# A change to a kernel

A Trainium2 kernel in raw Bass. Each change is traced through the code before it is run; then its result is given, and at the end why.

## The inputs

From the reference program:

~~~python
kernel_name = 'mk_adaln_d2_jaxref_r8_f47d68'
~~~

The reference program's inputs, by name, type and shape:

~~~text
L0_attn_x: float32 [8, 512, 128]
L0_attn_w_in: float32 [256, 128]
L0_attn_b_in: float32 [256]
L0_attn_w_out: float32 [128, 128]
L0_attn_b_out: float32 [128]
L0_attn_m_in_w: float32 [512, 128]
L0_attn_conv_w: float32 [256, 1, 4]
L0_attn_conv_b: float32 [256]
L0_attn_xproj_w: float32 [40, 256]
L0_attn_dt_w: float32 [256, 8]
L0_attn_dt_b: float32 [256]
L0_attn_A_log: float32 [256, 16]
L0_attn_Dp: float32 [256]
L0_attn_m_out_w: float32 [128, 256]
L0_ffn_wg: float32 [128, 8]
L0_ffn_W1: float32 [8, 128, 512]
L0_ffn_b1: float32 [8, 512]
L0_ffn_W2: float32 [8, 512, 128]
L0_ffn_b2: float32 [8, 128]
L0_c: float32 [8, 128]
L0_wmod: float32 [128, 768]
L1_attn_W_qkv: float32 [384, 128]
L1_attn_W_o: float32 [128, 128]
L1_ffn_router_weight: float32 [16, 128]
L1_ffn_e_bias: float32 [16]
L1_ffn_gate_w: float32 [16, 64, 128]
L1_ffn_up_w: float32 [16, 64, 128]
L1_ffn_down_w: float32 [16, 128, 64]
L1_ffn_sh_gate_w: float32 [128, 128]
L1_ffn_sh_up_w: float32 [128, 128]
L1_ffn_sh_down_w: float32 [128, 128]
L1_c: float32 [8, 128]
L1_wmod: float32 [128, 768]
~~~

## The kernel

This version passes the check below. Parts that the changes do not touch are left out, as marked.

~~~python
from contextlib import ExitStack
import concourse.bass as bass
from concourse import mybir
F32 = mybir.dt.float32
BF16 = mybir.dt.bfloat16
U32 = mybir.dt.uint32
ALU = mybir.AluOpType
ACT = mybir.ActivationFunctionType
AX = mybir.AxisListType
ds = bass.ds
P = 128
B = 8
T = 512
N = B * T
NT = N // P
NCH = 2
NS = 16
# ... lines 18 to 22 left out
UNITS = 2 * B
HP = P // 2
PAIRS_S = NS // 2
# ... lines 26 to 32 left out
    at, out = 0, {}
# ... lines 34 to 37 left out
OFF1, WIDTH1 = offsets(PACK1)
E0, F0 = 8, 512
CAP = int(N / E0 * 1.25) + 1
SLOTS = E0 * CAP
SLOT_TILES = -(-SLOTS // P)
ROWS = 112
RT = -(-CAP // ROWS)
# ... lines 45 to 59 left out
def layernorm_stage(nc, tag, W, xT, hT, scale, shift, prefetch=None, before=None):
    center = W[:, OFF1["center"][0]:OFF1["center"][1]]
    mean = W[:, OFF1["mean"][0]:OFF1["mean"][0] + 1]
    eps = W[:, OFF1["eps"][0]:OFF1["eps"][1]]
    ident = W[:, OFF1["ident"][0]:OFF1["ident"][1]]
    with ExitStack() as ctx:
        sem = lambda name: ctx.enter_context(nc.semaphore(f"{tag}_{name}"))
        sb = lambda name, w: ctx.enter_context(nc.sbuf_tensor(f"{tag}_{name}", [P, w], F32))
        ps = lambda name, w: [ctx.enter_context(nc.psum_tensor(f"{tag}_{name}{i}", [P, w], F32)) for i in range(2)]
# ... lines 69 to 77 left out
        with nc.Block() as block:
            if prefetch:
                @block.sync
                def _(sp):
# ... lines 82 to 84 left out
            def _(pe):
# ... lines 86 to 114 left out
            def _(act):
                for n in range(B + 4):
# ... lines 117 to 125 left out
                    if 0 <= b < B:
                        act.wait_ge(var_ready, b + 1)
                        nc.scalar.activation(four(sd, b), var[b % 2][:, :], ACT.Sqrt, bias=eps).then_inc(sd_ready, 1)
# ... lines 129 to 133 left out
            def _(dve):
# ... lines 135 to 151 left out
            if before:
                @block.gpsimd
                def _(pool):
                    before.pool(pool)
def dt_weights(W):
    at = OFF1["wmod0"][0] + NCH * T
    return W[:, at:at + NCH * NCH * P].rearrange("p (c m) -> p c m", c=NCH)
def mamba_stage(nc, x, pack1, W, xT, mod, identb, XP, convW, diagD, negA, sel, fold, nsel, c_rows, slots, y_tok):
    w = lambda name: W[:, OFF1[name][0]:OFF1[name][1]]
    with ExitStack() as ctx:
        sb = lambda name, shape, dt=F32: ctx.enter_context(nc.sbuf_tensor(name, shape, dt))
        ps = lambda name, n=1: ctx.enter_context(nc.psum_tensor(name, [P, n * T], F32))
        sem = lambda name: ctx.enter_context(nc.semaphore(name))
        pre = sb("pre", [P, 4 * T])
        UZ = [sb(f"UZ{i}", [P, 4 * T]) for i in range(2)]
        xd = W[0:2 * NS, OFF1["conv_w"][0]:OFF1["conv_w"][0] + T]
# ... lines 168 to 173 left out
        DU = [sb(f"DU{i}", [P, GRP, T]) for i in range(2)]
# ... lines 175 to 184 left out
        B_ready, Y_done, pp_ready, pp_copied, silu_done, softplus_step, dA_ready = (
            sem("B_ready"), sem("Y_done"), sem("pp_ready"), sem("pp_copied"), sem("silu_done"), sem("softplus_step"), sem("dA_ready"))
# ... lines 187 to 189 left out
        c_stored, c_loaded = sem("c_stored"), [sem("c_loaded0"), sem("c_loaded1")]
        dt_loaded, du_loaded = sem("dt_loaded"), sem("du_loaded")
        xtok, xn = (t[:, :, :].rearrange("p a (k d) -> p (a k) d", d=P) for t in (HS, PRS))
        small = DU[1][:, :, :].rearrange("p g t -> p (g t)")
        silu_c = small[:, 0:2 * B]
        gsign, gabs = (small[:, at:at + 4 * B].rearrange("p (l h b) -> p l h b", l=2, h=2) for at in (2 * B, 6 * B))
        mean, ssq, sd, rs = (small[:, at:at + NT] for at in range(128, 128 + 4 * NT, NT))
        xprojT = small[0:104, T:T + NCH * P]
# ... lines 198 to 202 left out
        act_made, mps_ready, mod_step = sem("act_made"), sem("mps_ready"), sem("mod_step")
        xps_ready, xT_ready, stat_step, root_step = sem("xps_ready"), sem("xT_ready"), sem("stat_step"), sem("root_step")
        nps_ready, h_ready, hp_ready, hp_done = sem("nps_ready"), sem("h_ready"), sem("hp_ready"), sem("hp_done")
        dtW_step, parts_made = sem("dtW_step"), sem("parts_made")
        y_cleared = sem("y_cleared")
# ... lines 208 to 214 stand in the diff
            if u is None:
                return FIRST.index(k)
            if isinstance(u, int):
                return first_of(u) + [x for x in ORDER if wanted(u, x, u < UNITS - 1)].index(k)
            return EACH * u + BEFORE + ORDER.index(k)
        def first_of(u):
# ... lines 221 to 230 stand in the diff
            if k == "x" and isinstance(u, int) and u >= UNITS - 4:
                return False
            return more and not (k[0] in "cz" and isinstance(u, int) and u >= UNITS - 2)
        def pe_step(pe, k, u, v, pv):
            step = k[:2] if k != "mout" and u is not None else k
            if k[-1] != "b" and (u is not None or used(u, k) >= 1):
                pe.wait_ge(pp_copied, used(u, step))
            if k == "mout":
                pe.wait_ge(fin_done, u + 1)
                for c in range(NCH):
                    last = nc.tensor.matmul(pp[:, :], w("m_out")[:, c * P:(c + 1) * P], chunk(YZ, c), start=c == 0, stop=c == NCH - 1)
            elif k[0] == "c":
                n, of = int(k[1]), v + 1 if u is not None or k.endswith("+") else v
                for tap in {"a": (0, 1), "b": (2, 3)}.get(k[-1], range(KC)):
                    last = nc.tensor.matmul(pp[:, :], convW[:, tap, n * P:(n + 1) * P], XP[:, ds((of + 1) * XW + tap, T)],
                                            start=tap == 0, stop=tap == KC - 1)
                if k.endswith("a"):
                    return
            elif k[0] == "z":
                n, of = int(k[1]), v + 1 if u is not None or k.endswith("+") else v
                last = nc.tensor.matmul(pp[:, :], w("m_in")[:, (2 + n) * P:(3 + n) * P], XP[:, ds((of + 1) * XW + PAD, T)], start=True, stop=True)
            elif k == "x":
                last = nc.tensor.matmul(pp[:, :], w("w_in")[:, (1 - pv) * P:(2 - pv) * P], XP[:, ds((u + 5 + pv) * XW + PAD, T)], start=True, stop=True)
            elif k == "xp":
                for c in range(NCH):
                    last = nc.tensor.matmul(pp[0:104, :], w("xproj")[:, c * 104:(c + 1) * 104], chunk(UZ[pv], c), start=c == 0, stop=c == NCH - 1)
            elif k[0] == "n":
                rows = slice(0, 32) if k == "n1" else slice(32, 64)
                last = nc.tensor.matmul(pp[0:104, :], nsel[rows, :], ST[pv][rows, :], start=False, stop=True, skip_group_check=True)
            else:
                n = int(k[1])
                if n == 0:
                    pe.wait_ge(silu_done, v + 2 if u is not None else 1)
                for c in range(NCH):
                    last = nc.tensor.matmul(pp[:, :], dtW[:, c, n * P:(n + 1) * P], chunk(UZ[pv], c), start=c == 0, stop=c == NCH - 1)
            last.then_inc(pp_ready, 1)
# ... lines 267 to 273 left out
        def pe_turn(pe, u, p, more):
            for j in range(3, NS + 3):
                if j + 2 < NS:
                    pe_spread(pe, 16 * u + j + 2, j + 2, p, False)
                elif more:
# ... lines 279 to 286 stand in the diff
                    pe.wait_ge(fin_done, u + 1)
                    for c in range(NCH):
                        nc.tensor.matmul(chunk(psY, c), diagD[:, c, :], chunk(UZ[p], c), start=True, stop=False)
                pe.wait_ge(prod_ready, 16 * u + n + 5)
                for h in range(2):
# ... lines 292 to 297 stand in the diff
                act.wait_ge(fin_done, u + 1)
                nc.scalar.activation(UZ[pv][:, :], pre[:, :], ACT.Silu).then_inc(silu_done, 1)
                return
            if k == "silu_u":
                act.wait_ge(pp_copied, used(None, "c1") + 1)
                nc.scalar.activation(UZ[0][:, 0:NCH * T], pre[:, 0:NCH * T], ACT.Silu).then_inc(silu_done, 1)
                return
            if k == "silu_z":
                act.wait_ge(pp_copied, used(None, "z1") + 1)
                nc.scalar.activation(UZ[0][:, NCH * T:], pre[:, NCH * T:], ACT.Silu).then_inc(silu_done, 1)
                return
            if k == "exp":
                act.wait_ge(pp_copied, used(u, "d1") + 1)
                nc.scalar.activation(ab[:, :], ab[:, :], ACT.Exp, scale=-1.0).then_inc(softplus_step, 1)
                return
            if k == "ln":
# ... lines 314 to 316 left out
            act.wait_ge(pp_ready, used(u, k) + 1)
            if k == "mout":
                nc.scalar.copy(XP[:, ds(u * XW + PAD, T)], pp[:, ::-1] if pv else pp[:, :]).then_inc(pp_copied, 1)
            elif k[0] == "c":
                n = int(k[1])
                if u is not None or k.endswith("+"):
                    act.wait_ge(silu_done, v + 2)
                nc.scalar.activation(chunk(pre, n), pp[:, :], ACT.Identity, bias=w("conv_b")[:, n:n + 1]).then_inc(pp_copied, 1)
            elif k[0] == "z":
                if u is not None or k.endswith("+"):
                    act.wait_ge(silu_done, v + 2)
                nc.scalar.activation(chunk(pre, 2 + int(k[1])), pp[:, :], ACT.Identity).then_inc(pp_copied, 1)
            elif k == "x":
                nc.scalar.activation(XP[:, ds((u + 5) * XW + PAD, T)], pp[:, :] if pv else pp[:, ::-1], ACT.Identity,
                                     bias=w("b_in")[:, 1 - pv:2 - pv]).then_inc(pp_copied, 1)
            elif k == "xp":
                if u is not None:
                    act.wait_ge(c_stored, 16 * v)
                nc.scalar.copy(ST[pv][0:32, :], pp[0:32, :])
                nc.scalar.copy(xd[:, :], pp[0:2 * NS, :]).then_inc(pp_copied, 1)
            elif k[0] == "n":
                rows = slice(32, 64) if k == "n1" else slice(64, 96)
                nc.scalar.copy(ST[pv][rows, :], pp[rows, :]).then_inc(pp_copied, 1)
            else:
# ... lines 341 to 345 left out
                nc.scalar.activation(chunk(rl, n), pp[:, :], ACT.Relu, bias=w("dt_b")[:, n:n + 1]).then_inc(pp_copied, 1)
# ... lines 347 to 381 left out
        def dve_scan(dve, g, s, u):
            dve.wait_ge(dA_ready, g + 1)
            dve.wait_ge(prod_ready, g + 1)
            if s in ASIDE:
                dve.wait_ge(x_ready, len(ASIDE) * u + ASIDE.index(s) + 1)
# ... lines 387 to 390 left out
            nc.vector.tensor_tensor_scan(H[s % 4][:, :], decay, x, 0.0, ALU.mult, ALU.add).then_inc(scan_done, 1)
        def dve_turn(dve, u, p, more):
# ... lines 393 to 402 left out
            dve.wait_ge(pp_ready, used(u, "mout") + 1)
# ... lines 404 to 421 left out
        def pool_dt(pool, v, pv):
            pool.wait_ge(softplus_step, 2 * v + 2)
            nc.gpsimd.tensor_tensor(rl[:, :], rl[:, :], ab[:, :], ALU.add).then_inc(dtu_ready, 1)
# ... lines 425 to 427 left out
        def pool_turn(pool, u, p, more):
            for j in range(3, NS + 3):
                if j + 2 in ASIDE:
                    pool_aside(pool, j + 2, u, p)
                if j + 2 - NS in ASIDE and more:
                    pool_aside(pool, j + 2 - NS, u + 1, 1 - p)
                if j < NS:
                    pool_state(pool, 16 * u + j, j, u, p)
                elif more:
                    pool_state(pool, 16 * u + j, j - NS, u + 1, 1 - p)
                if j == 7 and more:
                    pool_dt(pool, u + 1, 1 - p)
                if j == 9 and more:
# ... lines 441 to 445 left out
        def load_b(sp, v, i):
# ... lines 447 to 449 left out
            for r in range(2):
                rows = c_rows[ds(v * 2 * NS + r * PAIRS_S + a, b - a + 1), :][0:b - a + 1:b - a, :].unsqueeze(0)
                sp.dma_start(BS[i][r * HP:(r + 1) * HP, :, :], rows.to_broadcast([HP, 2, T])).then_inc(b_loaded[i], 16)
# ... lines 453 to 462 stand in the diff
                    load_b(sp, v, q)
                sp.wait_ge(prod_ready, 16 * v + 4 * q)
                for r in range(2):
                    rows = c_rows[ds(v * 2 * NS + NS + r * PAIRS_S + 2 * q, 2), :].rearrange("i t -> (i t)").unsqueeze(0)
                    sp.dma_start(CS[q % 2][r * HP:(r + 1) * HP, :, :].rearrange("p i t -> p (i t)"),
                                 rows.to_broadcast([HP, 2 * T])).then_inc(c_loaded[q % 2], 16)
# ... lines 469 to 474 stand in the diff
        half = lambda t, i: t[:, i * T:(i + 1) * T]
        slot = lambda b: XP[:, (2 * b + 2) * XW + PAD:(2 * b + 2) * XW + PAD + T]
        tokens = lambda t, g: t[:, 4 * GROUPS_X[g][0]:4 * GROUPS_X[g][1], :]
        stats = lambda t, g: t[:, 4 * GROUPS_X[g][0]:4 * GROUPS_X[g][1]]
        spread_out = lambda t, g: stats(t, g).unsqueeze(2).to_broadcast([P, 4 * (GROUPS_X[g][1] - GROUPS_X[g][0]), P])
        def pe_x(pe, b):
            for n, (first, _) in enumerate(LOADS_X):
# ... lines 482 to 488 left out
        def pe_mods(pe, first, end):
            for n in range(first, end):
                layer, j = divmod(n, 6)
                last = nc.tensor.matmul((psB if n < 2 else half(X[1], 1))[:, n * B:(n + 1) * B], w(f"wmod{layer}")[:, j * P:(j + 1) * P],
# ... lines 493 to 499 stand in the diff
                pe.wait_ge(h_ready, b - 1)
            for k in range(4):
# ... lines 502 to 509 left out
        def pe_dt(pe, part):
            if part == 0:
                pe.wait_ge(w_loaded[3], 16)
                pe.wait_ge(hp_done, 2)
                for c in range(NCH):
                    last = nc.tensor.transpose(psY[0:104, c * P:(c + 1) * P], w("xproj")[:, c * 104:(c + 1) * 104], w("ident"))
            else:
                pe.wait_ge(dtW_step, 2)
                for c in range(NCH):
                    last = nc.tensor.matmul(psY[:, T + c * NCH * P:T + (c + 1) * NCH * P],
# ... lines 520 to 530 stand in the diff
            if b == 0:
                act.wait_ge(mod_step, 2)
            nc.scalar.activation(slot(b), half(X[1], b % 2), ACT.Identity, scale=mod[:, 0, 1, b:b + 1], bias=mod[:, 0, 0, b:b + 1]).then_inc(h_ready, 1)
# ... lines 534 to 539 left out
        def act_nsel(act):
            pick = w("pick")
            nc.scalar.mul(nsel[:, 0:32], pick[0:64, :], 0.0)
# ... lines 543 to 549 stand in the diff
            wide = 4 * P * (GROUPS_X[g][1] - GROUPS_X[g][0])
            return DAF[:, 0:wide]
        DAF = DA[:, :, :, :].rearrange("p a c t -> p (a c t)")
        squares = lambda g: small_sq(g).rearrange("p (k d) -> p k d", d=P)
        v = nc.vector
        def dve_xT(dve, b):
            dve.wait_ge(xps_ready, b + 1)
            v.tensor_copy(half(xT, b), half(X[0], b % 2)).then_inc(xT_ready, 1)
        def dve_center(dve, g):
            for n, (first, _) in enumerate(LOADS_X):
# ... lines 560 to 568 stand in the diff
            v.tensor_reduce(stats(ssq, g), squares(g), AX.X, ALU.add).then_inc(stat_step, 1)
# ... lines 570 to 576 stand in the diff
            v.tensor_copy(mod[:, :, :, :].rearrange("p l j b -> p (l j b)")[:, 2 * B:], half(X[1], 1)[:, 2 * B:12 * B]).then_inc(mod_step, 1)
            dve.wait_ge(mod_step, 3)
            v.tensor_scalar(scales[:, 0, 1, 1, :], scales[:, 0, 1, 1, :], 1.0, None, ALU.add).then_inc(mod_step, 1)
            v.tensor_scalar(scales[:, 1, :, 1, :], scales[:, 1, :, 1, :], 1.0, None, ALU.add).then_inc(mod_step, 1)
            for layer in range(2):
                gate = scales[:, layer, :, 2, :]
                v.tensor_scalar(gsign[:, layer], gate, 0.0, 2.0, ALU.is_ge, ALU.mult).then_inc(mod_step, 1)
                v.scalar_tensor_tensor(gabs[:, layer], gate, -1.0, gate, ALU.mult, ALU.max).then_inc(mod_step, 1)
            dve.wait_ge(mod_step, 9)
            for layer in range(2):
                v.tensor_scalar(gabs[:, layer], gabs[:, layer], 0.25, None, ALU.max).then_inc(mod_step, 1)
            dve.wait_ge(mod_step, 11)
            for layer in range(2):
                v.scalar_tensor_tensor(scales[:, layer, :, 2, :], gsign[:, layer], -1.0, gabs[:, layer], ALU.add, ALU.mult).then_inc(mod_step, 1)
        with nc.Block() as block:
            @block.sync
            def _(sp):
                def load(n, first, last):
                    sp.dma_start(W[:, first:last], pack1[:, first:last]).then_inc(w_loaded[n], 16)
                def load_x(n):
                    part = slice(4 * LOADS_X[n][0], 4 * LOADS_X[n][1])
                    sp.dma_start(xtok[:, part, :], x.rearrange("(n p) d -> p n d", p=P)[:, part, :]).then_inc(x_loaded[n], 16)
                two, w_in, xproj = OFF1["wmod0"][0] + 2 * P, OFF1["w_in"][0], OFF1["xproj"][0]
                sp.dma_start(W[:, 0:P], pack1[:, 0:P]).then_inc(ident_loaded, 16)
# ... lines 601 to 611 stand in the diff
                        sp.dma_start(negA[r * HP:(r + 1) * HP, g * PAIRS_S:(g + 1) * PAIRS_S],
                                     pack1[g % 2 * HP:(g % 2 + 1) * HP, at:at + PAIRS_S]).then_inc(a_loaded, 16)
                sp.wait_ge(parts_made, 1)
                rows = slots[0:SLOT_TILES * P, :].rearrange("(p n) d -> p (n d)", p=P)
                for at in range(0, WIDE, GRP * T):
                    wide = min(GRP * T, WIDE - at)
                    sp.dma_start(rows[:, at:at + wide], zeros[:, 0:wide]).then_inc(zeroed, 16)
# ... lines 619 to 621 left out
                with sp.Fori(0, B - 2) as i:
# ... lines 623 to 628 left out
            def _(pe):
                pe.sem_inc(Y_done, 6)
                pe.wait_ge(ident_loaded, 16)
                pe_x(pe, 0)
                pe.wait_ge(act_made, 1)
# ... lines 634 to 660 left out
                pe.wait_ge(act_made, 2)
# ... lines 662 to 671 left out
                for s in range(5):
                    pe_spread(pe, s, s, 0, True)
                    if s != 1:
                        pe_step(pe, FIRST[9 + max(0, s - 1)], None, 0, 0)
# ... lines 676 to 678 left out
                with pe.Fori(0, B - 2) as i:
# ... lines 680 to 684 left out
                pe.wait_ge(pp_copied, used(UNITS - 1, "mout") + 1)
# ... lines 686 to 690 left out
            def _(act):
                act.wait_ge(w_loaded[0], 16)
                nc.scalar.activation(silu_c, W[:, OFF1["c0"][0]:OFF1["c1"][1]], ACT.Silu).then_inc(act_made, 1)
                nc.scalar.activation(small[:, 2 * T:2 * T + 1], eps, ACT.Sqrt)
                act_square(act, 0)
                act_deviation(act, 0)
                act.wait_ge(ident_loaded, 16)
                nc.scalar.copy(identb[:, :], w("ident"))
                act_nsel(act)
                act_h(act, 0)
                act.wait_ge(w_loaded[2], 16)
# ... lines 702 to 713 stand in the diff
                act_step(act, "d1", None, 0, 0)
                act_step(act, "exp", None, 0, 0)
                act.wait_ge(a_loaded, 128)
                nc.scalar.activation(negA[:, :], negA[:, :], ACT.Exp).then_inc(act_made, 1)
                act.wait_ge(act_made, 3)
                nc.scalar.mul(negA[:, :], negA[:, :], -1.0).then_inc(act_made, 1)
                act_step(act, "ln", None, 0, 0)
                act_h(act, 3)
                act_step(act, "xp", None, 0, 0)
                act_h(act, 4)
                act_step(act, "n1", None, 0, 0)
                act_h(act, 5)
                act_step(act, "n2", None, 0, 0)
                act_h(act, 6)
                act_step(act, "z0", None, 0, 0)
                act_h(act, 7)
                act_step(act, "z1", None, 0, 0)
                act_inputs(act, 1)
                act.wait_ge(act_made, 4)
# ... lines 733 to 739 left out
                with act.Fori(0, B - 2) as i:
# ... lines 741 to 745 left out
                act.wait_ge(pp_ready, used(UNITS - 1, "mout") + 2)
                nc.scalar.copy(XP[:, UNITS * XW + PAD:UNITS * XW + PAD + T], pp[:, ::-1]).then_inc(pp_copied, 1)
            @block.vector
            def _(dve):
                dve_center(dve, 0)
                dve_xT(dve, 0)
                dve.wait_ge(mps_ready, 1)
                v.tensor_copy(mod[:, 0, 0:2, :].rearrange("p j b -> p (j b)"), psB[:, 0:2 * B]).then_inc(mod_step, 1)
                dve.wait_ge(mod_step, 1)
                v.tensor_scalar(mod[:, 0, 1, :], mod[:, 0, 1, :], 1.0, None, ALU.add).then_inc(mod_step, 1)
# ... lines 756 to 776 stand in the diff
                nc.vector.memset(YZ[:, :], 0.0).then_inc(fin_done, 1)
                dve.sem_inc(scan_done, 2)
                dve.wait_ge(fin_done, 1)
# ... lines 780 to 786 left out
                with dve.Fori(0, B - 2) as i:
# ... lines 788 to 793 left out
            def _(pool):
# ... lines 795 to 802 left out
                nc.gpsimd.tensor_copy(sel[:, :, :].rearrange("k (i r) m -> k i r m", r=2), w("pick")[0:96, 0:NS].rearrange("k (r i) -> k i r", r=2).unsqueeze(3).to_broadcast([96, PAIRS_S, 2, HP])).then_inc(parts_made, 1)
                pool.wait_ge(ident_loaded, 16)
                nc.gpsimd.tensor_tensor(fold[:, :], w("ident")[:, 0:HP], w("ident")[:, HP:P], ALU.add).then_inc(parts_made, 1)
# ... lines 806 to 808 left out
                pool.sem_inc(prod_ready, 4)
# ... lines 810 to 821 left out
class MambaOutputs:
    def __init__(self, nc, ctx, W, XP, xT, gate):
        self.nc, self.W, self.XP, self.xT, self.gate = nc, W, XP, xT, gate
        self.ps = [ctx.enter_context(nc.psum_tensor(f"wo_ps{i}", [P, T], F32)) for i in range(2)]
        self.gated = [ctx.enter_context(nc.sbuf_tensor(f"wo_gated{i}", [P, T], F32)) for i in range(2)]
        sem = lambda name: ctx.enter_context(nc.semaphore(name))
# ... lines 828 to 838 left out
    def dve(self, dve, b):
# ... lines 840 to 842 left out
        self.nc.vector.tensor_scalar(self.gated[b % 2][:, :], self.ps[b % 2][:, :], self.W[:, OFF1["b_out"][0]:OFF1["b_out"][1]],
                                     self.gate(b), ALU.add, ALU.mult).then_inc(self.gated_ready, 1)
    def pool(self, pool):
        for b in range(B):
            pool.wait_ge(self.gated_ready, b + 1)
            x = self.xT[:, b * T:(b + 1) * T]
            self.nc.gpsimd.tensor_tensor(x, x, self.gated[b % 2][:, :], ALU.add).then_inc(self.x_ready, 1)
def route_stage(nc, W, W2, hT, slots, cw, W3, pack3):
    w = lambda name: W2[:, OFF2[name][0]:OFF2[name][1]]
    G = NT // GT
    with ExitStack() as ctx:
        sb = lambda name, shape, dt=F32: ctx.enter_context(nc.sbuf_tensor(name, shape, dt))
        sem = lambda name: ctx.enter_context(nc.semaphore(name))
# ... lines 856 to 863 left out
        ps = lambda name, shape: [ctx.enter_context(nc.psum_tensor(f"{name}{i}", shape, F32)) for i in range(2)]
# ... lines 865 to 871 left out
        with nc.Block() as block:
            @block.sync
            def _(sp):
# ... lines 875 to 877 left out
            def _(pe):
# ... lines 879 to 903 left out
            def _(act):
# ... lines 905 to 911 left out
            def _(dve):
# ... lines 913 to 932 left out
                def place(q):
# ... lines 934 to 941 left out
                    v.tensor_tensor(pos[:, :, :], psPN[p][:, 0, :].rearrange("p (t e) -> p t e", e=E0),
                                    tot[:, :, :].rearrange("p e t -> p t e"), ALU.add).then_inc(counted, 1)
# ... lines 944 to 964 left out
            def _(pool):
# ... lines 966 to 974 left out
def experts_stage(nc, W, W2, slots, y_tok, w1, b1, w2):
# ... lines 976 to 978 left out
    with ExitStack() as ctx:
        sb = lambda name, shape, dt=F32: ctx.enter_context(nc.sbuf_tensor(name, shape, dt))
        sem = lambda name: ctx.enter_context(nc.semaphore(name))
# ... lines 982 to 989 left out
        yt = sb("yt", [P, E0 * RT * P])
        tps = [ctx.enter_context(nc.psum_tensor(f"stp{i}", [P, 4, P], F32)) for i in range(2)]
        psH = [ctx.enter_context(nc.psum_tensor(f"psH{i}", [P, HALF], F32)) for i in range(4)]
        psO = [ctx.enter_context(nc.psum_tensor(f"psO{i}", [P, P], F32)) for i in range(2)]
        s_loaded = [sem(f"s_loaded{i}") for i in range(4)]
        w_loaded = [sem(f"ew_loaded{i}") for i in range(2)]
        tps_ready, sT_ready, H_ready, hs_ready, O_ready, yt_ready = (
            sem("stp_ready"), sem("sT_ready"), sem("H_ready"), sem("hs_ready"), sem("O_ready"), sem("yt_ready"))
# ... lines 998 to 1001 left out
        with nc.Block() as block:
            @block.sync
            def _(sp):
                for i in range(4):
                    sp.dma_start(stok[:, cuts[i]:cuts[i + 1], :], src[:, cuts[i]:cuts[i + 1], :]).then_inc(s_loaded[i], 16)
                with sp.Fori(0, E0 // 2) as i:
                    for q in range(2):
                        e = 2 * i + q
                        sp.wait_ge(O_ready, RT * e + RT)
                        sp.dma_start(W1R[q][:, :], w1[ds(e * P, P), :]).then_inc(w_loaded[q], 16)
                        sp.dma_start(B1R[q][:, :], b1[ds(e * P, P), :]).then_inc(w_loaded[q], 16)
                        sp.dma_start(W2R[q][:, :, :], w2[ds(e * F0, F0), :].rearrange("(c p) d -> p c d", p=P)).then_inc(w_loaded[q], 16)
            @block.tensor
            def _(pe):
                pe.sem_inc(O_ready, 2 * RT)
                pe.sem_inc(H_ready, 8)
                for g, tiles in enumerate(groups):
                    if tiles[0] in cuts:
                        pe.wait_ge(s_loaded[cuts.index(tiles[0])], 16)
                    if g >= 2:
                        pe.wait_ge(sT_ready, g - 1)
                    for k, t in enumerate(tiles):
                        if t in cuts:
                            pe.wait_ge(s_loaded[cuts.index(t)], 16)
# ... lines 1026 to 1028 left out
                with pe.Fori(0, E0 // 2) as i:
                    for q in range(2):
                        pe.wait_ge(w_loaded[q], 48 * i + 48)
                        for n, (at, wide) in enumerate(parts):
                            for f in range(NF):
                                k = 16 * i + 8 * q + 4 * n + f
                                pe.wait_ge(hs_ready, k + 1)
                                nc.tensor.matmul(psH[f][:, 0:wide], W1R[q][:, f * P:(f + 1) * P],
                                                 sT[:, ds((2 * i + q) * CAP + at, wide)], start=True, stop=True).then_inc(H_ready, 1)
                    for q in range(2):
                        pe.wait_ge(hs_ready, 16 * i + 8 * q + 12)
                        for r in range(RT):
                            rows = min(ROWS, CAP - r * ROWS)
                            pe.wait_ge(yt_ready, RT * (2 * i + q) + r + 1)
                            for f in range(NF):
                                last = nc.tensor.matmul(psO[r % 2][0:rows, :], hs[q][:, f, r * ROWS:r * ROWS + rows],
                                                        W2R[q][:, f, :], start=f == 0, stop=f == NF - 1)
# ... lines 1046 to 1056 stand in the diff
                        for n, (at, wide) in enumerate(parts):
                            for f in range(NF):
                                act.wait_ge(H_ready, 16 * i + 8 * q + 4 * n + f + 9)
                                nc.scalar.activation(hs[q][:, f, at:at + wide], psH[f][:, 0:wide], ACT.Gelu,
                                                     bias=B1R[q][:, f:f + 1]).then_inc(hs_ready, 1)
            @block.vector
            def _(dve):
# ... lines 1064 to 1068 left out
                dve.wait_ge(ids_loaded, 16 * E0)
# ... lines 1070 to 1073 left out
                spare = w("overflow")[0:ROWS, :]
                v.tensor_tensor(empty[:, 0:NT], empty[:, 0:NT], spare, ALU.mult).then_inc(id_step, 1)
                v.scalar_tensor_tensor(empty[:, NT:], spare[:, 0:E0 * RT - NT], float(N), empty[:, NT:], ALU.add, ALU.mult).then_inc(id_step, 1)
# ... lines 1077 to 1089 stand in the diff
                for e in range(E0):
                    for r in range(RT):
                        rows = min(ROWS, CAP - r * ROWS)
                        pool.wait_ge(yt_ready, RT * e + r + 1 + 2)
                        nc.gpsimd.indirect_dma_start(y_tok, bass.IndirectOffsetOnAxis(ap=row_at[0:rows, RT * e + r:RT * e + r + 1], axis=0),
                                                     yt[0:rows, (RT * e + r) * P:(RT * e + r + 1) * P], None).then_inc(stored, 16)
                pool.wait_ge(stored, 16 * E0 * RT)
def attention_stage(nc, W, W3, tiles, scratch_q, scratch_k, m_scratch, hT, xT, identb, gate, y_tok, cw, moe_gate, scale, shift):
# ... lines 1098 to 1104 left out
    with ExitStack() as ctx:
        sb = lambda name, shape, dt=F32: ctx.enter_context(nc.sbuf_tensor("a_" + name, shape, dt))
        ps = lambda name: ctx.enter_context(nc.psum_tensor("a_" + name, [P, T], F32))
        sem = lambda name: ctx.enter_context(nc.semaphore("a_" + name))
# ... lines 1109 to 1127 left out
        psO, mb = ps("psO"), ps("mb")
# ... lines 1129 to 1180 left out
        def pe_use(pe, name, n, t2, p1):
# ... lines 1182 to 1191 left out
            elif name[0] == "M":
                rows = mb[:, 0:T // 2].bitcast(BF16)
# ... lines 1194 to 1300 left out
        def act_turn(act, c):
            for slot in SLOTS_T:
# ... lines 1303 to 1306 left out
                if slot == 2 and c.more_m:
                    act.wait_ge(mb_ready, 9 if isinstance(c.t, int) and c.t == 0 else v_used(c.t))
                    nc.scalar.copy(HB[:, :], hT[:, ds((c.t + 1) * T, T)]).then_inc(act_copy, 1)
                if slot in PART_SLOTS and c.more_p:
                    act_part(act, c.t + 2, PART_SLOTS[slot])
                if slot % 2 == 0:
# ... lines 1313 to 1318 left out
                    nc.scalar.copy(OT[(slot // 2 - 1) % 2][:, :], psO[:, :]).then_inc(O_copied, 1)
# ... lines 1320 to 1346 left out
        def dve_use(dve, name, n, t, t2, p1):
# ... lines 1348 to 1365 left out
            elif name[0] == "M":
                half = "AB".index(name[1])
                rows = mb[:, 0:T // 2].bitcast(BF16)
                if not isinstance(t, int) or t >= 0:
                    dve.wait_ge(m_loaded[half], 16 * t + 16)
                v.tensor_copy(MTS[half][:, :], rows[0:24, :]).then_inc(mb_used, 1)
            elif name == "F":
                v.tensor_copy(OF[:, :], mb[:, :]).then_inc(mb_used, 1)
            else:
                x = xT[:, ds(t * T, T)]
                v.scalar_tensor_tensor(x, mb[:, :], gate(t), x, ALU.mult, ALU.add).then_inc(mb_used, 1)
# ... lines 1377 to 1388 left out
        def pool_rope(pool, b, x, step, used):
            q = parts[x]
            if step == 0:
                pool.wait_ge(mb_used, used)
                if x or b > 0:
                    pool.wait_ge(part_step, 4 * b + 2 * x)
                nc.gpsimd.tensor_tensor(QR[:, :], TA[:, :], TB[:, :], ALU.add).then_inc(rope_step, 1)
# ... lines 1396 to 1415 left out
        def send_maxima(sp, b, half, used, pb):
            sp.wait_ge(mb_used, used)
            rows = m_scratch[ds(48 * b + 24 * half, 24), :]
            sp.dma_start(rows, MTS[half][:, :]).then_inc(m_stored[half], 16)
            sp.wait_ge(m_stored[half], 16 * b + 16)
            sp.dma_start(qst[pb][MROW:MROW + 3, half * 8 * T:(half + 1) * 8 * T],
                           rows.rearrange("(s h) t -> s (h t)", s=3)).then_inc(m_loaded[half], 16)
# ... lines 1423 to 1425 left out
        eps = W[:, OFF1["eps"][0]:OFF1["eps"][1]]
# ... lines 1427 to 1459 left out
        def act_square(act, b):
            act.wait_ge(copied, b + 1)
            if b >= 2:
                act.wait_ge(var_ready, b - 1)
            nc.scalar.activation(sq[b % 2][:, :], tile(hT, b), ACT.Square).then_inc(sq_ready, 1)
        def act_deviation(act, b):
            act.wait_ge(var_ready, b + 1)
            nc.scalar.activation(four(sd, b), psO[:, 0:4], ACT.Sqrt, bias=eps).then_inc(sd_ready, 1)
# ... lines 1468 to 1470 left out
        def dve_residual(dve, b):
            dve.wait_ge(gps_ready, b + 1)
            nc.vector.scalar_tensor_tensor(tile(xT, b), psS[0][:, :], moe_gate(b), tile(xT, b), ALU.mult, ALU.add).then_inc(x_ready, 1)
# ... lines 1474 to 1491 left out
        def act_lead(act, n):
            if n + 1 < B:
                act_weights(act, n + 1)
            if n - 1 < B:
                act_square(act, n - 1)
            if n - 2 < B:
                act_deviation(act, n - 2)
            act_shift(act, n - 4)
# ... lines 1500 to 1507 left out
        with nc.Block() as block:
            @block.sync
            def _(sp):
# ... lines 1511 to 1533 left out
            def _(pe):
# ... lines 1535 to 1566 left out
                pe.sem_inc(PV_done, 1)
# ... lines 1568 to 1582 left out
            def _(act):
                nc.scalar.activation(warm[:, :], eps, ACT.Sqrt)
# ... lines 1585 to 1587 left out
                act_square(act, 0)
                act_deviation(act, 0)
                act_square(act, 1)
# ... lines 1591 to 1596 left out
                act_deviation(act, 1)
                act_part(act, 0, 0)
                act_square(act, 2)
# ... lines 1600 to 1603 left out
                act_deviation(act, 2)
                act_part(act, 0, 3)
                act_square(act, 3)
                act_weights(act, 5)
# ... lines 1608 to 1619 stand in the diff
                turns(act, lambda c: act_turn(act, c))
            @block.vector
            def _(dve):
# ... lines 1623 to 1659 left out
            def _(pool):
# ... lines 1661 to 1678 left out
def group_stage(nc, W, W4, hT, xT, gate, c_tok, out):
# ... lines 1680 to 1690 left out
    with ExitStack() as ctx:
        sb = lambda name, shape, dt=F32: ctx.enter_context(nc.sbuf_tensor("g_" + name, shape, dt))
        ps = lambda name: ctx.enter_context(nc.psum_tensor("g_" + name, [P, T], F32))
        sem = lambda name: ctx.enter_context(nc.semaphore("g_" + name))
# ... lines 1695 to 1710 left out
        c_stored, stored = sem("c_stored"), [sem("stored0"), sem("stored1")]
# ... lines 1712 to 1748 left out
        with nc.Block() as block:
            @block.tensor
            def _(pe):
# ... lines 1752 to 1780 left out
            def _(act):
                act_queue(act, "L", 0)
                for i in range(END):
# ... lines 1784 to 1786 left out
                    if i < CHUNKS:
# ... lines 1788 to 1790 left out
                        nc.scalar.activation(SG[i % 2][:, :], psG[i % 2][:, :], ACT.Silu).then_inc(SG_ready, 1)
# ... lines 1792 to 1797 left out
            def _(pool):
# ... lines 1799 to 1803 left out
            def _(dve):
# ... lines 1805 to 1813 left out
                for at, x, y in ((0, g4[:, :, :, 0], g4[:, :, :, 1]), (1, g4[:, :, :, 2], g4[:, :, :, 3]),
# ... lines 1815 to 1817 left out
                    v.tensor_tensor(pair[:, :, :, at], x, y, ALU.add).then_inc(step, 1)
# ... lines 1819 to 1851 left out
                for i in range(EARLY, CHUNKS + LAG + 2):
# ... lines 1853 to 1866 left out
                    if c == FC - 1 and n >= 4:
                        dve.wait_ge(D_done, FC * b + FC)
                        v.scalar_tensor_tensor(batch(xT, b), psY[b % 2][:, :], gate(b), batch(xT, b), ALU.mult, ALU.add).then_inc(x_done, 1)
            @block.sync
            def _(sp):
                o = out.rearrange("(n p) d -> p n d", p=P)
                rows = c_tok.rearrange("(c r) n -> r c n", r=2)
# ... lines 1874 to 1896 left out
def program(nc, ins, out):
    with ExitStack() as ctx:
        sb = lambda name, shape, dt=F32: ctx.enter_context(nc.sbuf_tensor(name, shape, dt))
        W = sb("W", [P, WIDTH1])
# ... lines 1901 to 1905 left out
        slots = nc.dram_tensor("slot_rows", (SLOT_TILES * P + N, ROW), F32).ap()
        y_tok = nc.dram_tensor("y_tok", (SLOT_TILES * P + E0 * RT * P, P), F32).ap()
        c_rows = nc.dram_tensor("c_rows", (UNITS * 2 * NS, T), F32).ap()
        XP = sb("work", [P, (UNITS + 1) * XW])
        hT, W3, tiles, W4 = XP[:, 0:N], XP[:, N:N + WIDTH3], XP[:, N + WIDTH3:N + WIDTH3 + 5 * T], XP[:, N:N + WIDTH4]
        with ExitStack() as mamba:
            msb = lambda name, shape, dt=F32: mamba.enter_context(nc.sbuf_tensor(name, shape, dt))
# ... lines 1913 to 1917 left out
            nsel = msb("nsel", [64, 104], BF16)
# ... lines 1919 to 1928 left out
        c_tok = nc.dram_tensor("c_tok", (E1, N), F32).ap()
        group_stage(nc, W, W4, hT, xT, modv(1, 5), c_tok, out)
def kernel(**inputs):
# ... lines 1932 to 1948 left out
    xp = m["xproj_w"]
# ... lines 1950 to 1995 left out
    ins["slots"] = nc.dram_tensor("slots", (SLOT_TILES * P + N, P), F32).ap()
    ins["scratch_q"] = nc.dram_tensor("scratch_q", (2, 3, 3, P, T), BF16).ap()
    ins["scratch_k"] = nc.dram_tensor("scratch_k", (2, 3, P, T), BF16).ap()
    ins["m_scratch"] = nc.dram_tensor("m_scratch", (B * 48, T), BF16).ap()
# ... lines 2000 to 2004 left out
~~~

## The check

Each version is built for the chip and then run in the instruction-level simulator with its race detector on. The run must end, and the outputs must be finite and agree with the reference within bounds. A version can fail by a data race, a semaphore race, a deadlock, NaN or inf, wrong values, a read of memory that it has not written, or a refusal by the build. The simulator fills memory that was never written with NaN and refuses most reads of bytes that still belong to an earlier tile. The race detector takes semaphore waits and drains, with what follows from them, as order. Queue order serves between TensorE's matmuls and transposes, except in the row-tile case below; on another engine it does not order a compute instruction's write after an earlier compute instruction's read, whatever the distance. It also counts as data races, when nothing orders them, two engines on one PSUM bank and 32-partition quadrant, reads included; two matmuls from different row tiles of one tiling mode into one bank and quadrant; and two Pool instructions in which different Q7 cores both read or both write the same 16 partitions, the cores being counted from each operand's start partition. A wait on an engine's compute instruction covers its earlier compute instructions. Most reads of SBUF or PSUM bytes last written under another tensor's name are refused, padding included.

## Change 1, to the kernel above

~~~diff
--- before.py
+++ after.py
@@ -208,7 +208,7 @@
         chunk = lambda t, c: t[:, c * T:(c + 1) * T]
         both = lambda t: t.rearrange("p (c t) -> p c t", c=NCH)
         ASIDE = (3, 7, 11, 15)
-        ORDER = ("mout", "d0", "d1", "x", "xp", "n1", "n2", "c0", "c1", "z0", "z1")
+        ORDER = ("mout", "d0", "d1", "xp", "n1", "n2", "c0", "c1", "z0", "z1", "x")
         FIRST = ("c0", "c1", "d0", "d1", "xp", "n1", "n2", "z0", "z1", "c0+", "c1+", "z0+", "z1+")
         BEFORE, EACH = len(FIRST), len(ORDER)
         def used(u, k):
@@ -221,10 +221,10 @@
             if isinstance(u, int):
                 return BEFORE + sum(wanted(j, x, j < UNITS - 1) for j in range(u) for x in ORDER)
             return EACH * u + BEFORE
-        PE_AT = {3: ("mout",), 4: ("d0",), 5: ("d1",), 6: ("x",), 8: ("xp",), 10: ("n1",), 11: ("n2",),
-                 12: ("c0a",), 13: ("c0b",), 14: ("c1a",), 15: ("c1b",), 16: ("z0",), 17: ("z1",)}
-        ACT_AT = {3: ("silu", "mout"), 4: ("d0",), 5: ("d1", "exp"), 6: ("ln",), 7: ("x",), 9: ("xp",), 10: ("n1",), 11: ("n2",),
-                  13: ("c0",), 15: ("c1",), 16: ("z0",), 17: ("z1",)}
+        PE_AT = {3: ("mout",), 4: ("d0",), 5: ("d1",), 8: ("xp",), 10: ("n1",), 11: ("n2",),
+                 12: ("c0a",), 13: ("c0b",), 14: ("c1a",), 15: ("c1b",), 16: ("z0",), 17: ("z1",), 18: ("x",)}
+        ACT_AT = {3: ("silu", "mout"), 4: ("d0",), 5: ("d1", "exp"), 6: ("ln",), 9: ("xp",), 10: ("n1",), 11: ("n2",),
+                  13: ("c0",), 15: ("c1",), 16: ("z0",), 17: ("z1",), 18: ("x",)}
         def wanted(u, k, more):
             if k == "mout":
                 return True
@@ -279,8 +279,9 @@
                     if j + 2 == NS:
                         pe.wait_ge(pp_copied, used(u, "n2") + 1)
                     pe_spread(pe, 16 * u + j + 2, j + 2 - NS, 1 - p, False)
-                for k in PE_AT.get(j, ()):
-                    if wanted(u, k, more):
+                steps = [k for k in PE_AT.get(j, ()) if wanted(u, k, more)]
+                for k in steps:
+                    if k != "x":
                         pe_step(pe, k, u, u + 1, 1 - p)
                 n = j - 3
                 if n == 0:
@@ -292,6 +293,8 @@
                     last = nc.tensor.matmul(psY[h * HP:(h + 1) * HP, n % 2 * T:(n % 2 + 1) * T], fold[:, :], chunk(PR[n % 4], h),
                                             start=False, stop=n >= NS - 2)
                 last.then_inc(Y_done, 1)
+                if "x" in steps:
+                    pe_step(pe, "x", u, u + 1, 1 - p)
         def act_step(act, k, u, v, pv):
             if k == "silu":
                 act.wait_ge(pp_copied, first_of(u))
@@ -453,10 +456,14 @@
         def send_c(sp, v, pv, u):
             sp.wait_ge(dtu_ready, 2 * v + 1)
             spread_halves(sp, rl, DT[pv], dt_loaded)
-            sp.wait_ge(pp_copied, used(u, "xp") + 1)
-            sp.dma_start(c_rows[ds(v * 2 * NS, 2 * NS), :], xd[:, :]).then_inc(c_stored, 16)
+            if u is not None:
+                sp.wait_ge(pp_copied, used(u, "xp") + 1)
+                sp.dma_start(c_rows[ds(v * 2 * NS, 2 * NS), :], xd[:, :]).then_inc(c_stored, 16)
             sp.wait_ge(dtu_ready, 2 * v + 2)
             spread_halves(sp, ab, DU[pv], du_loaded)
+            if u is None:
+                sp.wait_ge(pp_copied, used(u, "xp") + 1)
+                sp.dma_start(c_rows[ds(v * 2 * NS, 2 * NS), :], xd[:, :]).then_inc(c_stored, 16)
             sp.wait_ge(c_stored, 16 * v + 16)
             for q in range(4):
                 if q < 2:
@@ -469,6 +476,7 @@
         WIDE = SLOT_TILES * ROW
         ZERO_PARTS = -(-WIDE // (GRP * T))
         GROUPS_X = [(0, 1), (1, 4), (4, B)]
+        CENTERED, SUMMED, NORMAL = (3, 9, 13), (4, 10, 16), (6, 15, 18)
         LOADS_X = [(0, 1), (1, 4), (4, 6), (6, B)]
         eps = W[:, OFF1["eps"][0]:OFF1["eps"][1]]
         scales = mod[:, :, :, :].rearrange("p l (h j) b -> p l h j b", h=2)
@@ -493,7 +501,7 @@
                                         silu_c[:, layer * B:(layer + 1) * B], start=True, stop=True)
             last.then_inc(mps_ready, 1)
         def pe_xn(pe, b):
-            pe.wait_ge(stat_step, 6 + 6 * [b < end for _, end in GROUPS_X].index(True))
+            pe.wait_ge(stat_step, NORMAL[[b < end for _, end in GROUPS_X].index(True)])
             if b == 1:
                 pe.wait_ge(mod_step, 3)
             if b >= 2:
@@ -520,11 +528,11 @@
                                             xprojT[96:104, c * P:(c + 1) * P], w("dt_w")[96:104, :], start=True, stop=True)
             last.then_inc(dtW_step, 1)
         def act_square(act, g):
-            act.wait_ge(stat_step, 6 * g + 3)
+            act.wait_ge(stat_step, CENTERED[g])
             out = small_sq(g)
             nc.scalar.activation(out, tokens(xn, g).rearrange("p k d -> p (k d)"), ACT.Square).then_inc(root_step, 1)
         def act_deviation(act, g):
-            act.wait_ge(stat_step, 6 * g + 4)
+            act.wait_ge(stat_step, SUMMED[g])
             nc.scalar.activation(stats(sd, g), stats(ssq, g), ACT.Sqrt, bias=eps, scale=1.0 / P).then_inc(root_step, 1)
         def act_h(act, b):
             act.wait_ge(nps_ready, b + 1)
@@ -543,7 +551,7 @@
             nc.scalar.mul(nsel[:, 96:104], pick[0:64, 0:8], 0.0)
             nc.scalar.mul(nsel[32:64, 32:64], pick[32:64, :], 0.0)
             nc.scalar.mul(nsel[0:32, 32:64], pick[0:32, :], -1.0)
-            nc.scalar.mul(nsel[:, 64:96], pick[0:64, :], -1.0)
+            nc.scalar.mul(nsel[:, 64:96], pick[0:64, :], -1.0).then_inc(act_made, 1)
         def small_sq(g):
             if g == 0:
                 return YZ[:, 0:T]
@@ -560,9 +568,9 @@
                 if GROUPS_X[g][0] <= first < GROUPS_X[g][1]:
                     dve.wait_ge(x_loaded[n], 16)
             v.tensor_reduce(stats(mean, g), tokens(xtok, g), AX.X, ALU.add).then_inc(stat_step, 1)
-            dve.wait_ge(stat_step, 6 * g + 1)
+            dve.wait_ge(stat_step, CENTERED[g] - 2)
             v.tensor_scalar(stats(mean, g), stats(mean, g), -1.0 / P, None, ALU.mult).then_inc(stat_step, 1)
-            dve.wait_ge(stat_step, 6 * g + 2)
+            dve.wait_ge(stat_step, CENTERED[g] - 1)
             v.tensor_tensor(tokens(xn, g), tokens(xtok, g), spread_out(mean, g), ALU.add).then_inc(stat_step, 1)
         def dve_squares(dve, g):
             dve.wait_ge(root_step, 2 * g + 1)
@@ -570,7 +578,7 @@
         def dve_normal(dve, g):
             dve.wait_ge(root_step, 2 * g + 2)
             v.reciprocal(stats(rs, g), stats(sd, g)).then_inc(stat_step, 1)
-            dve.wait_ge(stat_step, 6 * g + 5)
+            dve.wait_ge(stat_step, NORMAL[g] - 1)
             v.tensor_tensor(tokens(xn, g), tokens(xn, g), spread_out(rs, g), ALU.mult).then_inc(stat_step, 1)
         def dve_mods(dve):
             dve.wait_ge(mps_ready, 2)
@@ -601,11 +609,11 @@
                 load_x(0)
                 load(0, P, two)
                 load(1, two, w_in)
+                load_x(1)
                 load(2, w_in, xproj)
-                load_x(1)
-                load(3, xproj, WIDTH1)
                 load_x(2)
                 load_x(3)
+                load(3, xproj, WIDTH1)
                 for g in range(GRP):
                     for r in range(2):
                         at = OFF1["a_log"][0] + g // 2 * NS + r * PAIRS_S
@@ -702,12 +710,11 @@
                 act_inputs(act, 0)
                 act_square(act, 1)
                 act_deviation(act, 1)
-                nc.scalar.activation(small[:, 2 * T + 1:2 * T + 2], eps, ACT.Silu).then_inc(act_made, 1)
                 act_step(act, "c0", None, 0, 0)
+                act_square(act, 2)
                 act_step(act, "c1", None, 0, 0)
+                act_deviation(act, 2)
                 act_step(act, "silu_u", None, 0, 0)
-                act_square(act, 2)
-                act_deviation(act, 2)
                 act_h(act, 1)
                 act_step(act, "d0", None, 0, 0)
                 act_h(act, 2)
@@ -756,21 +763,19 @@
                 dve_squares(dve, 0)
                 dve_normal(dve, 0)
                 dve_center(dve, 1)
+                dve_mods(dve)
                 dve_xT(dve, 1)
-                dve_mods(dve)
-                dve_xT(dve, 2)
                 dve_squares(dve, 1)
+                dve_center(dve, 2)
                 dve_normal(dve, 1)
                 dve.wait_ge(dtW_step, 1)
                 v.tensor_copy(xprojT, psY[0:104, 0:NCH * P]).then_inc(dtW_step, 1)
-                dve_xT(dve, 3)
-                dve_center(dve, 2)
+                dve_xT(dve, 2)
+                dve_squares(dve, 2)
                 dve.wait_ge(dtW_step, 3)
                 v.tensor_copy(dtW[:, :, :], psY[:, T:].rearrange("p (c m) -> p c m", c=NCH)).then_inc(dtW_step, 1)
-                dve_xT(dve, 4)
-                dve_squares(dve, 2)
                 dve_normal(dve, 2)
-                for b in range(5, B):
+                for b in range(3, B):
                     dve_xT(dve, b)
                 nc.vector.memset(DA[:, :, :, 0], 0.0).then_inc(stat_step, 1)
                 dve.wait_ge(stat_step, 19)
@@ -1046,11 +1051,11 @@
                             last.then_inc(O_ready, 1)
             @block.scalar
             def _(act):
+                act.sem_inc(hs_ready, 4)
                 act.wait_ge(s_loaded[3], 16)
                 for e in range(E0):
                     rows = slots[e * CAP:e * CAP + RT * ROWS, :].rearrange("(r p) d -> p r d", p=ROWS)
                     act.dma_start(ids[:, e * RT:e * RT + RT, :], rows[:, :, P:ROW].bitcast(U32)).then_inc(ids_loaded, 16)
-                act.sem_inc(hs_ready, 4)
                 with act.Fori(0, E0 // 2) as i:
                     for q in range(2):
                         act.wait_ge(O_ready, RT * (2 * i + q) + RT)
@@ -1077,13 +1082,11 @@
                 dve.wait_ge(id_step, 4)
                 v.tensor_tensor(row_at[:, :], idf[:, :], empty[:, :], ALU.add).then_inc(id_step, 1)
                 dve.sem_inc(yt_ready, 2)
-                with dve.Fori(0, E0 // 2) as i:
-                    for q in range(2):
-                        for r in range(RT):
-                            rows = min(ROWS, CAP - r * ROWS)
-                            dve.wait_ge(O_ready, RT * (2 * i + q) + r + 1 + 2 * RT)
-                            nc.vector.tensor_tensor(yt[0:rows, ds(((2 * i + q) * RT + r) * P, P)], psO[r % 2][0:rows, :],
-                                                    w("b2")[0:rows, ds((2 * i + q) * P, P)], ALU.add).then_inc(yt_ready, 1)
+                for e in range(E0):
+                    for r in range(RT):
+                        rows, at = min(ROWS, CAP - r * ROWS), (RT * e + r) * P
+                        dve.wait_ge(O_ready, RT * e + r + 1 + 2 * RT)
+                        v.tensor_tensor(yt[0:rows, at:at + P], psO[r % 2][0:rows, :], w("b2")[0:rows, e * P:(e + 1) * P], ALU.add).then_inc(yt_ready, 1)
             @block.gpsimd
             def _(pool):
                 pool.wait_ge(id_step, 5)
@@ -1608,12 +1611,10 @@
                 act_square(act, 4)
                 act_deviation(act, 3)
                 act_weights(act, 6)
-                for n in range(6, B + 1):
+                for n in range(6, B + 4):
                     act_lead(act, n)
                 for step in range(4):
                     act_part(act, 1, step)
-                for n in range(B + 1, B + 4):
-                    act_lead(act, n)
                 act.sem_inc(O_copied, 1)
                 for k in range(2):
                     act_exps(act, 0, k)
~~~

### Trace

1. The hunks, in diff order:
- `ORDER`: "x" becomes the last user of PSUM tile `pp`; this alters `used` values on `pp_ready`/`pp_copied`.
- `PE_AT`/`ACT_AT`: "x" goes from 6/7 to 18.
- `pe_turn`: "x" is issued after the `psY` matmuls.
- `send_c`: for u None the `c_rows` store follows the `ab` spread.
- `CENTERED`, `SUMMED`, `NORMAL`: new `stat_step` values in `pe_xn`, `act_square`, `act_deviation`, `dve_center`, `dve_normal`.
- `act_nsel`: gains an `act_made` increment; the warm Silu that carried one goes.
- SP: load order changed.
- ACT: square 2 and deviation 2 move before `silu_u`.
- DVE: prologue reordered.
- Experts: `hs_ready` increment moves up; the DVE loop is unrolled.
- Attention: `act_lead` 9 to 11 come before `act_part(act, 1, ...)`.

2. Does `used` still match the issue order on `pp`? PE issues mout(3), d0(4), d1(5), xp(8), n1(10), n2(11), c0, c1, z0, z1(17), x(18); that is `ORDER`. For symbolic u, x has index 13 + 11u + 10, and the next mout 13 + 11(u+1) = 11u + 24. At u = 0, x waits for `pp_copied` 23, the copy of z1, and the next mout waits for 24. For integer u = 12, `first_of` gives 13 + 12·11 = 145, the same as `EACH * u + BEFORE`. From UNITS-4 = 12 on, x is unwanted, so the counts shrink consistently. `silu` waits for `first_of(u)`, which includes the x copy. The n1/n2 accumulation onto xp has nothing in between. The counts agree.

3. Is step 18 reached? `for j in range(3, NS + 3)` ends at 18 on PE. ACT's loop is left out; it already reaches 17, and the other printed turn loops use the same range.

4. Could x at 18 close a cycle? PE's x waits for the z1 copy, ACT step 17, whose matmul precedes PE's `prod_ready` wait at j = 18. ACT's x then waits for PE past `prod_ready` 16u + 20, the product of state 15. Spreads run at j + 2, so at j = 18 state 20 is being spread. The call for state 15 stood at j = 13, so its product likely needs no later ACT step on the printed structure. No cycle appears.

5. Who reads what x writes, and when? Turn u writes slot u + 5. Conv and z in turn u' read slot (u' + 2) + 1 = u' + 3, so slot u + 5 is read in turn u + 2. In turn u + 1 mout waits for the x copy on `pp_copied`, and PE is in order afterwards. Odd u overwrites slot u + 5, which its own matmul read; `pp_ready` orders that. Even u reads u + 6 and writes u + 5. Closed.

6. `send_c`, u None: `dtu_ready` 2 comes from Pool after softplus, not from xp. The store still waits for xp's copy and `c_stored` is still waited at 16 before reading. ACT's xp in turn 0 waits for 16·1, given here. The non-None path is unchanged.

7. `stat_step` counted in the new DVE order: center 0 gives 1 to 3, squares 0 gives 4, normal 0 gives 5 and 6, center 1 gives 7 to 9, squares 1 gives 10, center 2 gives 11 to 13, normal 1 gives 14 and 15, squares 2 gives 16, normal 2 gives 17 and 18, the memset 19. CENTERED (3, 9, 13), SUMMED (4, 10, 16), NORMAL (6, 15, 18) match. The inner waits are 11 and 12 for center 2, 14 and 17 for normals. `wait_ge(stat_step, 19)` holds. The Trainium skill's VectorE page warns that queue order does not make a same-engine read-after-write safe; each such pair here keeps its wait.

8. `DAF` is shared by squares 1 (columns 0:1536) and squares 2 (0:2048). Can ACT overwrite before DVE's reduce reads? `act_square(act, 2)` waits for 13, above squares 1 at 10. `root_step` stays 1 to 6 in order. Closed.

9. Does ACT's early square 2 and deviation 2 deadlock? Square 2 needs center 2, which follows mods, xT(1) and squares 1. Before the change deviation 1 (ahead of c0) already needed mods and xT(2). So PE reached those without c0's copy. Deviation 2 needs squares 2, after `dtW_step` 1 and xT(2). `dtW_step` 1 is PE's `pe_dt` part 0, which builds the `dtW` that d0 uses and so stands before the d0 that waits for `silu_done`. No wait on `silu_u` is forced ahead of it.

10. xT(1) now follows mods, xT(2) follows `dtW_step` 1, and xT(3) follows normal 2. With `X[0]` double buffered, a `pe_x(3)` before the mods, a `pe_x(4)` before part 0 or a `pe_x(5)` before part 1 would hang. PE's order is in left-out lines 634 to 660, so this stays open.

11. `act_made`: silu_c 1, nsel 2, the exponential 3, the negation 4; the waits for 3 and 4 match. PE's wait for 2 now covers nsel, an in-order ACT instruction, but not inputs 0 or deviation 1. `hp_done` counts the inputs, and `pp_ready`/`pp_copied` order c0. All increments are on ACT, so no semaphore race. The removed warm wrote a column that no printed line reads.

12. Loads: each has its own `w_loaded[n]`/`x_loaded[n]` and the ranges are unchanged. Only issue order moves.

13. Experts: `hs_ready` 4 earlier lets PE past `k + 1` for k = 0 to 3, onto fresh `psH` tiles. Banks are 2 + 4 + 2 = 8, so `psH` shares none with `stp`. `sT` is guarded by transposes' copies on another semaphore, in left-out lines. The unrolled DVE loop waits for RT·e + r + 1 + 2·RT, the same value with e = 2i + q, and writes the same `yt` columns and reads the same `b2` columns. `rows` is at most ROWS = 112. Pool's waits for `yt_ready` still match.

14. Attention: leads 9 to 11 do deviation 7 and shifts 5 to 7 only, since `n - 1 < B` and `n + 1 < B` fail. They use `var_ready` and their own normal chain. Would PE need `act_part(1)` first? That order is left out in lines 1535 to 1566; a hang would need PE or DVE to place part 1 ahead of these leads and block on ACT. Nothing printed shows it.

15. Weighing: every printed count agrees, and buffers reused earlier (`DAF`, `XP` slots, `pp`) keep a wait. What remains is the possible deadlock from hidden PE orders in steps 10 and 14. The riskiest new access is ACT's early square 2 into `DAF`, closed by `act.wait_ge(stat_step, CENTERED[g])` at 13. The forecast is a pass.

Verdict before the run: it passes the check (chance of passing: 73 in 100).

### Result

The version passed the check. It also gave the right result on a Trainium2 chip.

## Why change 1 passed

A near version deadlocked:

~~~text
DeadlockException: Deadlock detected!
simulate(): machine quiescent with 39 timeline(s) still parked — deadlock:
  core 0 I-1435: parked on SemWait { wait: SyncWait { sync_type: semaphore, id: 136, ant_name: Some("stat_step"), wait_mode: sem_ge_imm, wait_value: Some(15), wait_reg: None }, receive_overhead_ns: 8 }
  core 0 I-2236: parked on SemWait { wait: SyncWait { sync_type: semaphore, id: 136, ant_name: Some("stat_step"), wait_mode: sem_ge_imm, wait_value: Some(13), wait_reg: None }, receive_overhead_ns: 7 }
[cut]
~~~

From that version to this one:

~~~diff
--- before.py
+++ after.py
@@ -477,4 +477,5 @@
         ZERO_PARTS = -(-WIDE // (GRP * T))
         GROUPS_X = [(0, 1), (1, 4), (4, B)]
+        CENTERED, SUMMED, NORMAL = (3, 9, 13), (4, 10, 16), (6, 15, 18)
         LOADS_X = [(0, 1), (1, 4), (4, 6), (6, B)]
         eps = W[:, OFF1["eps"][0]:OFF1["eps"][1]]
@@ -501,5 +502,5 @@
             last.then_inc(mps_ready, 1)
         def pe_xn(pe, b):
-            pe.wait_ge(stat_step, 6 + 6 * [b < end for _, end in GROUPS_X].index(True))
+            pe.wait_ge(stat_step, NORMAL[[b < end for _, end in GROUPS_X].index(True)])
             if b == 1:
                 pe.wait_ge(mod_step, 3)
@@ -528,9 +529,9 @@
             last.then_inc(dtW_step, 1)
         def act_square(act, g):
-            act.wait_ge(stat_step, 6 * g + 3)
+            act.wait_ge(stat_step, CENTERED[g])
             out = small_sq(g)
             nc.scalar.activation(out, tokens(xn, g).rearrange("p k d -> p (k d)"), ACT.Square).then_inc(root_step, 1)
         def act_deviation(act, g):
-            act.wait_ge(stat_step, 6 * g + 4)
+            act.wait_ge(stat_step, SUMMED[g])
             nc.scalar.activation(stats(sd, g), stats(ssq, g), ACT.Sqrt, bias=eps, scale=1.0 / P).then_inc(root_step, 1)
         def act_h(act, b):
@@ -568,7 +569,7 @@
                     dve.wait_ge(x_loaded[n], 16)
             v.tensor_reduce(stats(mean, g), tokens(xtok, g), AX.X, ALU.add).then_inc(stat_step, 1)
-            dve.wait_ge(stat_step, 6 * g + 1)
+            dve.wait_ge(stat_step, CENTERED[g] - 2)
             v.tensor_scalar(stats(mean, g), stats(mean, g), -1.0 / P, None, ALU.mult).then_inc(stat_step, 1)
-            dve.wait_ge(stat_step, 6 * g + 2)
+            dve.wait_ge(stat_step, CENTERED[g] - 1)
             v.tensor_tensor(tokens(xn, g), tokens(xtok, g), spread_out(mean, g), ALU.add).then_inc(stat_step, 1)
         def dve_squares(dve, g):
@@ -578,5 +579,5 @@
             dve.wait_ge(root_step, 2 * g + 2)
             v.reciprocal(stats(rs, g), stats(sd, g)).then_inc(stat_step, 1)
-            dve.wait_ge(stat_step, 6 * g + 5)
+            dve.wait_ge(stat_step, NORMAL[g] - 1)
             v.tensor_tensor(tokens(xn, g), tokens(xn, g), spread_out(rs, g), ALU.mult).then_inc(stat_step, 1)
         def dve_mods(dve):
~~~

The change moves `dve_center(dve, 2)` ahead of `dve_normal(dve, 1)`, and only DVE lines raise `stat_step`. So the groups no longer take six increments each in turn. In the new order center 2 brings the count to 11, 12 and 13, after squares 1 at 10. `CENTERED, SUMMED, NORMAL = (3, 9, 13), (4, 10, 16), (6, 15, 18)` matches that.

The near version has the new order but the old formulas. DVE's reduce for group 2 raises the count to 11. Then `dve.wait_ge(stat_step, 6 * g + 1)` asks for 13, and the only engine that could raise it further is parked there. That is I-2236, `wait_value: Some(13)`. I-1435, `wait_value: Some(15)`, fits `act.wait_ge(stat_step, 6 * g + 3)` in `act_square(act, 2)`. The message names neither source line, so both pairings are likely; the values fit exactly.

In the passing kernel before the change normal 1 stood before center 2. The count was 12 when center 2 began, so its reduce gave 13 and the formula held.

The rule comes from the code: a wait placed on the sole producing queue must not ask for more than the increments issued before it there, or it never returns; one that asks for fewer can pass before the last of them. The passing version waits for `CENTERED[g] - 2`, 11 at that place.

The trace in hindsight. Step 7 decided it: it recounted `stat_step` from 1 to 19 in the new DVE order and checked each table entry and the inner waits 11 and 12, the very place where the near version stopped. Steps 3, 9, 10, 13 and 14 rested partly on left-out lines; step 9 inferred where `pe_dt` part 0 stands. The pass settles the open doubts of 10 and 14: the hidden PE orders around `pe_x` and the attention leads do not hang in this version, and the chip run was right too.

To carry over. When a change interleaves groups that shared one counting semaphore through a formula such as `6 * g + 1`, recount every increment in the new issue order and compare each wait, first those on the producing queue itself.
